# A change to a kernel

A Trainium2 kernel in raw Bass. Each change is traced through the code before it is run; then its result is given, and at the end why.

## The inputs

From the reference program:

~~~python
kernel_name = 'mk_decoder_postln_d1_seqx_r2_1c31dc'
~~~

The reference program's inputs, by name, type and shape:

~~~text
x: float32 [8, 512, 512]
ctx_1024: float32 [8, 512, 512]
L0_attn_qn_w: float32 [512]
L0_attn_qn_b: float32 [512]
L0_attn_q_w: float32 [512, 512]
L0_attn_q_b: float32 [512]
L0_attn_kvn_w: float32 [512]
L0_attn_kvn_b: float32 [512]
L0_attn_kv_w: float32 [512, 1024]
L0_attn_kv_b: float32 [1024]
L0_attn_out_w: float32 [512, 512]
L0_attn_out_b: float32 [512]
L0_attn_ln_w: float32 [32]
L0_attn_ln_b: float32 [32]
L0_attn_rh_w: float32 [512, 1]
L0_attn_rh_b: float32 [1]
L0_xattn_Wq: float32 [512, 512]
L0_xattn_Wk: float32 [512, 512]
L0_xattn_Wv: float32 [512, 512]
L0_ffn_cn_w1: float32 [512, 512]
L0_ffn_cn_b1: float32 [512]
L0_ffn_cn_w2: float32 [512, 256]
L0_ffn_cn_b2: float32 [256]
L0_ffn_cn_w3: float32 [256, 128]
L0_ffn_cn_b3: float32 [128]
L0_ffn_cn_w4: float32 [128, 1]
L0_ffn_cn_b4: float32 [1]
L0_ffn_gc_w1: float32 [512, 256]
L0_ffn_gc_b1: float32 [256]
L0_ffn_gc_w2: float32 [256, 128]
L0_ffn_gc_b2: float32 [128]
L0_ffn_gc_w3: float32 [128, 1]
L0_ffn_gc_b3: float32 [1]
L0_ffn_adaptive_range: float32 [1]
~~~

## The kernel

This version passes the check below. Parts that the changes do not touch are left out, as marked.

~~~python
from contextlib import ExitStack
import numpy as np
import concourse.bass as bass
from concourse import mybir
F32 = mybir.dt.float32
F32R = mybir.dt.float32r
ACT = mybir.ActivationFunctionType
ALU = mybir.AluOpType
AX_X = mybir.AxisListType.X
P = 128
B, S, D = 8, 512, 512
T = S // P
K = D // P
H, HD = 16, 32
G = 4
HG = H // G
GQ = HG * HD
EPS = 1e-5
DVE_STEPS, POOL_STEPS = 55, 40
QS_DONE = tuple(T * HG * min(i + 1, 14) // 14 for i in range(16))
KS_DONE = tuple(T * HG * min(i, 12) // 12 for i in range(16))
PROJECT_DONE = (3, 5, 6, 8, 10, 11, 13, 15, 16, 16, 16, 16, 16, 16, 16, 16)
WEIGH_AT = (5, 8, 11, 14)
TURN_AT, SAVE_AFTER = (9, 11), (2, 4, 7, 9)
OUT_AT, ADD_AFTER, OUT_BANK = (10, 12, 15, 15), (11, 13, 15, 15), (1, 1, 0, 1)
Z_AT, Z_HIGH_AT, Z_LOW_AFTER = (13, 13, 14, 14), (13, 13, 15, 15), (13, 14, 15, 15)
MAX_AT, SAVE_MAX_AT = 14, 14
X_NORM_AT, STATS_AFTER, FINAL_AFTER, SHIFT_AFTER = (5, 6, 7, 8), (6, 8, 10, 12), 6, 12
MEAN_AFTER, VAR_AFTER, SQUARE_AT = (0, 1), (3, 4), (1, 2)
TURN_HIGH_AT, TURN_LOW_AFTER = (10, 12), (11, 13)
NORM_AFTER, ATTN_HIGH_AT, ATTN_LOW_AFTER = (15, 15, 0, 1), 2, 3
SIDES = (1, 0)
ROW = 3 * HD
def counts(value):
    return not isinstance(value, int) or value > 0
def in_registers(eng, *values):
    for value in values:
        if not isinstance(value, int):
            eng.compute_val(value)
def rows(dram, b):
    return dram[bass.ds(b, 1)].rearrange("o (t p) d -> p (o t) d", p=P)
class Steps:
    def __init__(self):
        self.base, self.n = 0, 0
    def next(self):
        self.n += 1
        return self.base + self.n
    def loop(self, i, per):
        self.start, self.per = self.base + self.n, per
        self.base, self.n = self.start + i * per, 0
    def end(self, passes):
        assert self.n == self.per, (self.n, self.per)
        self.base, self.n = self.start + passes * self.per, 0
def within(done, i):
    return range(done[i - 1] if i else 0, done[i])
def attention_phase(nc, x, x1, w):
    ctx = ExitStack()
    with ctx:
        def sb(name, shape, dt=F32):
            return ctx.enter_context(nc.sbuf_tensor("a_" + name, shape, dt))
        def sem(name):
            return ctx.enter_context(nc.semaphore("a_" + name))
        w_hi = sb("w_hi", [P, K, G, 3 * GQ], F32R)
        w_lo = sb("w_lo", [P, K, G, 3 * GQ], F32R)
        wo_hi = sb("wo_hi", [P, K, D], F32R)
        wo_lo = sb("wo_lo", [P, K, D], F32R)
        qkv_bias = sb("qkv_bias", [P, G, 3 * GQ])
        out_bias = sb("out_bias", [P, D])
        rh_w = sb("rh_w", [P, D])
        rh_b = sb("rh_b", [P, 1])
        head_w = sb("head_w", [P, HD])
        head_b = sb("head_b", [P, HD])
        norm_wb = sb("norm_wb", [P, 4, K])
        cos = sb("cos", [P, T, HD // 2])
        sin = sb("sin", [P, T, HD // 2])
        ident = sb("ident", [P, P])
        ones = sb("ones", [P, HD])
        minus_half = sb("minus_half", [P, T * HG])
        z = sb("z", [P, T, D])
        stats = sb("stats", [P, T, 6])
        moments = sb("moments", [P, T, 2])
        rstd_x = sb("rstd_x", [P, T])
        shift_x = sb("shift_x", [P, T])
        per_step = sb("per_step", [P, T])
        eps_next = sb("eps_next", [P, T])
        eps_now = sb("eps_now", [P, T])
        zT_hi = sb("zT_hi", [P, K, S], F32R)
        zT_lo = sb("zT_lo", [P, K, S], F32R)
        qk = sb("qk", [P, T, 2 * HG, HD])
        v = sb("v", [P, G, T, GQ])
        turn = sb("turn", [P, 2, T * HG * HD])
        n = sb("n", [P, 2, T * HG, HD])
        mean = sb("mean", [P, 2, T * HG])
        rstd = sb("rstd", [P, 2, T * HG])
        nT_hi = sb("nT_hi", [P, 2, S], F32R)
        nT_lo = sb("nT_lo", [P, 2, S], F32R)
        stack = sb("stack", [P, 2, 2 * HG, S], F32R)
        neg_max = sb("neg_max", [P, T, ROW + HG])
        probs = sb("probs", [P, 2, HG, S])
        inverse = sb("inverse", [P, S])
        attnT_hi = sb("attnT_hi", [P, G, S], F32R)
        attnT_lo = sb("attnT_lo", [P, G, S], F32R)
        y = sb("y", [P, T, D])
        raw_kv = probs[:, :, :, :].rearrange("p a b c -> p (a b c)").rearrange(
            "p (k c g n) -> p k c g n", k=K, c=2, g=G)
        raw_q = v[:, :, :, :].rearrange("p a b c -> p (a b c)").rearrange("p (k g n) -> p k g n", k=K, g=G)
        raw_out = raw_kv[:, 0:2].rearrange("p k c g n -> p (k c g n)").rearrange("p (k n) -> p k n", k=K)
        def ps(name):
            return ctx.enter_context(nc.psum_tensor("a_" + name, [P, S], F32))
        bank_max = [ps("max0"), ps("max1")]
        bank_exp = [ps("exp0"), ps("exp1")]
        bank_o, bank_sum = ps("o"), ps("sum")
        bank_t = [ps("t0"), ps("t1")]
        load, load_w, load_out = sem("load"), sem("load_w"), sem("load_out")
        const_done, bias_mm, w_high, w_low = sem("const_done"), sem("bias_mm"), sem("w_high"), sem("w_low")
        out_high, split_done = sem("out_high"), sem("split_done")
        x_in, xvar_done, xrstd_done = sem("x_in"), sem("xvar_done"), sem("xrstd_done")
        xshift_done, z_done = sem("xshift_done"), sem("z_done")
        zT_done, zhi_done, zlo_done = sem("zT_done"), sem("zhi_done"), sem("zlo_done")
        qkv_done, qkv_saved = sem("qkv_done"), sem("qkv_saved")
        turned, mean_done, centred, squared = sem("turned"), sem("mean_done"), sem("centred"), sem("squared")
        var_done, n_done = sem("var_done"), sem("n_done")
        nT_done, nThi_done, nTlo_done = sem("nT_done"), sem("nThi_done"), sem("nTlo_done")
        stacked = [sem("stacked%d" % h) for h in range(HG)]
        score_done, max_done = sem("score_done"), sem("max_done")
        maxrow_done, maxrow_saved = sem("maxrow_done"), sem("maxrow_saved")
        keyscore_done, exp_done, pv_done = sem("keyscore_done"), sem("exp_done"), sem("pv_done")
        attn_done, attn_high, attnT_done = sem("attn_done"), sem("attn_high"), sem("attnT_done")
        out_done, y_in, y_biased, y_sum, x1_out = sem("out_done"), sem("y_in"), sem("y_biased"), sem("y_sum"), sem("x1_out")
        dve_step, pool_step = sem("dve_step"), sem("pool_step")
        loads_w = [(raw_q[:, k], w["q_w"].rearrange("(k p) (g n) -> p k g n", p=P, n=GQ)[:, k]) for k in range(K)]
        loads_w += [(raw_kv[:, k, c], w["kv_w"].rearrange("(k p) (c g n) -> p k c g n", p=P, c=2, n=GQ)[:, k, c])
                    for k in range(K) for c in range(2)]
        loads = [(norm_wb[:, :, :], w["norm_wb"])]
        loads += [(qkv_bias[:, :, 0:GQ], w["q_b"].rearrange("(g n) -> g n", g=G).partition_broadcast(P))]
        loads += [(qkv_bias[:, :, (c + 1) * GQ:(c + 2) * GQ],
                   w["kv_b"].rearrange("(c g n) -> c g n", c=2, g=G)[c].partition_broadcast(P)) for c in range(2)]
        loads += [(out_bias[:, :], w["out_b"].partition_broadcast(P)),
                  (rh_w[:, :], w["rh_w"].rearrange("n o -> (n o)").partition_broadcast(P)),
                  (rh_b[:, :], w["rh_b"].partition_broadcast(P))]
        loads += [(head_w[:, :], w["ln_w"].partition_broadcast(P)), (head_b[:, :], w["ln_b"].partition_broadcast(P))]
        loads += [(cos[:, :, :], w["cos"].rearrange("(t p) i -> p t i", p=P)),
                  (sin[:, :, :], w["sin"].rearrange("(t p) i -> p t i", p=P))]
        block = ctx.enter_context(nc.Block())
        def run(eng, unit, steps=None, per=0):
            unit(0, 0, 4, False)
            with eng.Fori(0, B - 2) as b:
                if steps:
                    steps.loop(b, per)
                for g in range(1, G):
                    unit(b, g, 4, True)
                unit(b + 1, 0, 4, True)
            if steps:
                steps.end(B - 2)
            for g in range(1, G):
                unit(B - 2, g, 4, False)
            for g in range(G):
                unit(B - 1, g, G - 1 - g, False)
        @block.sync
        def _(sp):
            def regroup(U, par):
                if counts(U - 1):
                    sp.wait_ge(keyscore_done, T * HG * (U - 1))
                sp.wait_ge(nTlo_done, 2 * U + 2)
                for h in range(HG):
                    src = slice(h * HD, (h + 1) * HD)
                    for j, c, parts in ((h, 0, (nT_hi, nT_lo, nT_hi)), (HG + h, 1, (nT_hi, nT_hi, nT_lo))):
                        for r, part in enumerate(parts):
                            sp.dma_start(stack[r * HD:(r + 1) * HD, par, j, :].bitcast(F32), part[src, c, :].bitcast(F32)).then_inc(stacked[h], 16)
            def unit(b, g, left, more):
                if left >= 2:
                    regroup(G * b + g + 2, g % 2)
                if g == 0 and counts(b):
                    sp.wait_ge(y_sum, T * (b + 1))
                    sp.dma_start(rows(x1, b - 1), y[:, :, :]).then_inc(x1_out, 16)
                if g == 1:
                    if counts(b):
                        sp.wait_ge(x1_out, 16 * b)
                    sp.dma_start(y[:, :, :], rows(x, b)).then_inc(y_in, 16)
                    if more:
                        sp.wait_ge(zT_done, T * (b + 2))
                        sp.dma_start(z[:, :, :], rows(x, b + 2)).then_inc(x_in, 16)
            sp.dma_start(z[:, :, :], rows(x, 0)).then_inc(x_in, 16)
            for dst, src in loads:
                sp.dma_start(dst, src).then_inc(load, 16)
            for dst, src in loads_w:
                sp.dma_start(dst, src).then_inc(load_w, 16)
            sp.wait_ge(zT_done, T)
            sp.dma_start(z[:, :, :], rows(x, 1)).then_inc(x_in, 16)
            sp.wait_ge(w_low, 2 * K)
            sp.wait_ge(bias_mm, 1)
            sp.dma_start(raw_out, w["out_w"].rearrange("(k p) n -> p k n", p=P)).then_inc(load_out, 16)
            regroup(0, 0)
            regroup(1, 1)
            run(sp, unit)
            sp.wait_ge(y_sum, T * (B + 1))
            sp.dma_start(rows(x1, B - 1), y[:, :, :]).then_inc(x1_out, 16)
            sp.wait_ge(x1_out, 16 * B)
        @block.gpsimd
        def _(pool):
            steps = Steps()
            nc.gpsimd.memset(ident[:, :], 0.0).then_inc(pool_step, 1)
            pool.wait_ge(pool_step, steps.next())
            nc.gpsimd.affine_select(out=ident[:, :], in_=ident[:, :], compare_op=ALU.not_equal, fill=1.0,
                                    base=0, pattern=[[-1, P]], channel_multiplier=1).then_inc(const_done, 1)
            nc.gpsimd.memset(ones[:, :], 1.0).then_inc(const_done, 1)
            nc.gpsimd.memset(neg_max[:, :, :], 0.0).then_inc(const_done, 1)
            nc.gpsimd.memset(minus_half[:, :], -0.5).then_inc(pool_step, 1)
            pool.wait_ge(pool_step, steps.next())
            def x_rstd(b):
                pool.wait_ge(xvar_done, b + 1)
                nc.gpsimd.tensor_tensor(rstd_x[:, :], rstd_x[:, :], minus_half[:, 0:T], ALU.pow).then_inc(xrstd_done, 1)
# ... lines 213 to 233 left out
            def wide(a):
                return a.unsqueeze(2).broadcast_to((P, T * HG, HD))
            def centre(U, s):
                c = SIDES[s]
                pool.wait_ge(mean_done, 2 * U + s + 1)
                nc.gpsimd.tensor_tensor(n[:, c], n[:, c], wide(mean[:, c]), ALU.subtract).then_inc(centred, 1)
# ... lines 240 to 253 left out
            def add_bias(b, t):
                pool.wait_ge(y_in, 16 * (b + 1))
                nc.gpsimd.tensor_tensor(y[:, t, :], y[:, t, :], out_bias[:, :], ALU.add).then_inc(y_biased, 1)
            def unit(b, g, left, more):
                U = G * b + g
# ... lines 259 to 290 left out
        def _(dve):
# ... lines 292 to 312 left out
                in_registers(dve, step)
                dve.wait_ge(split_done, 1)
                dve.wait_ge(dve_step, step)
            def x_final(b):
                for t in range(T):
                    last = nc.vector.bn_aggr(moments[:, t, :], stats[:, t, :])
                last.then_inc(dve_step, 1)
                dve.wait_ge(dve_step, steps.next())
                if counts(b):
                    dve.wait_ge(z_done, T * b)
                nc.vector.tensor_scalar(rstd_x[:, :], moments[:, :, 1], 1.0, EPS, ALU.mult, ALU.add).then_inc(xvar_done, 1)
                nc.vector.tensor_scalar(per_step[:, :], per_step[:, :], rh_b[:, 0:1], 0.01, ALU.add, ALU.mult).then_inc(dve_step, 1)
                dve.wait_ge(dve_step, steps.next())
                nc.vector.tensor_scalar(per_step[:, :], per_step[:, :], 0.5, 2.0, ALU.max, ALU.min).then_inc(dve_step, 1)
                dve.wait_ge(dve_step, steps.next())
                nc.vector.tensor_tensor(per_step[:, :], per_step[:, :], per_step[:, :], ALU.mult).then_inc(dve_step, 1)
                dve.wait_ge(dve_step, steps.next())
                nc.vector.reciprocal(per_step[:, :], per_step[:, :]).then_inc(dve_step, 1)
                dve.wait_ge(dve_step, steps.next())
                nc.vector.tensor_scalar(eps_next[:, :], per_step[:, :], EPS, None, ALU.mult).then_inc(dve_step, 1)
                dve.wait_ge(dve_step, steps.next())
            def x_shift(b):
                dve.wait_ge(xrstd_done, b + 1)
                nc.vector.scalar_tensor_tensor(shift_x[:, :], moments[:, :, 0], -1.0, rstd_x[:, :], ALU.mult,
                                               ALU.mult).then_inc(xshift_done, 1)
            def z_low(b, t):
                at = slice(t * P, (t + 1) * P)
                dve.wait_ge(zhi_done, T * b + t + 1)
                nc.vector.tensor_tensor(zT_lo[:, :, at], bank_t[t % 2][:, :].rearrange("p (k n) -> p k n", k=K),
                                        zT_hi[:, :, at].bitcast(F32), ALU.subtract).then_inc(zlo_done, 1)
            def save_qkv(U, g, t):
                dve.wait_ge(qkv_done, T * U + t + 1)
                if t == 0:
                    if counts(U):
                        dve.wait_ge(turned, 2 * U)
                bank = bank_t[t % 2]
                nc.vector.tensor_tensor(qk[:, t].rearrange("p h i -> p (h i)"), bank[:, 0:2 * GQ],
                                        qkv_bias[:, g, 0:2 * GQ], ALU.add)
                nc.vector.tensor_tensor(v[:, g, t, :], bank[:, 2 * GQ:3 * GQ],
                                        qkv_bias[:, g, 2 * GQ:3 * GQ], ALU.add).then_inc(qkv_saved, 1)
            def head_mean(U, s):
                c = SIDES[s]
                dve.wait_ge(turned, 2 * U + s + 1)
                nc.vector.tensor_reduce(mean[:, c], n[:, c], AX_X, ALU.add).then_inc(dve_step, 1)
                dve.wait_ge(dve_step, steps.next())
                nc.vector.tensor_scalar(mean[:, c], mean[:, c], 1.0 / HD, None, ALU.mult).then_inc(mean_done, 1)
            def head_var(U, s, first_of_batch):
                c = SIDES[s]
                if first_of_batch and s == 0:
                    nc.vector.tensor_copy(eps_now[:, :], eps_next[:, :]).then_inc(dve_step, 1)
                    dve.wait_ge(dve_step, steps.next())
                dve.wait_ge(squared, 2 * U + s + 1)
                nc.vector.tensor_reduce(rstd[:, c], turn[:, c, :].rearrange("p (n i) -> p n i", i=HD), AX_X, ALU.add).then_inc(dve_step, 1)
                dve.wait_ge(dve_step, steps.next())
                var = rstd[:, c].rearrange("p (t h) -> p t h", t=T)
                nc.vector.scalar_tensor_tensor(var, var, 1.0 / HD, eps_now[:, :].unsqueeze(2).broadcast_to((P, T, HG)),
                                               ALU.mult, ALU.add).then_inc(var_done, 1)
            def turn_low(U, s, bank):
                c = SIDES[s]
                dve.wait_ge(nThi_done, 2 * U + s + 1)
                nc.vector.tensor_tensor(nT_lo[:, c, :], bank[:, :], nT_hi[:, c, :].bitcast(F32),
                                        ALU.subtract).then_inc(nTlo_done, 1)
            def row_max(U, i):
                h, t = divmod(i, T)
                dve.wait_ge(score_done, T * HG * U + i + 1)
                if i == 0:
                    if counts(U):
                        dve.wait_ge(maxrow_done, U)
                nc.vector.tensor_reduce(neg_max[:, t, ROW + h:ROW + h + 1], bank_max[i % 2][:, :], AX_X, ALU.max,
                                        negate=True).then_inc(max_done, 1)
            def normalise(W, c):
                at = slice(c * P, (c + 1) * P)
                if c == 0:
                    dve.wait_ge(pv_done, T * W + T)
                nc.vector.reciprocal(inverse[:, at], bank_sum[:, at]).then_inc(dve_step, 1)
                dve.wait_ge(dve_step, steps.next())
                last = nc.vector.tensor_tensor(bank_o[:, at], bank_o[:, at], inverse[:, at], ALU.mult)
                if c < T - 1:
                    last.then_inc(dve_step, 1)
                    dve.wait_ge(dve_step, steps.next())
                else:
                    last.then_inc(attn_done, 1)
            def attn_low(W, g):
                dve.wait_ge(attn_high, W + 1)
                nc.vector.tensor_tensor(attnT_lo[:, g, :], bank_o[:, :], attnT_hi[:, g, :].bitcast(F32),
                                        ALU.subtract).then_inc(attnT_done, 1)
            def add_out(b, t):
                dve.wait_ge(y_biased, T * b + t + 1)
                dve.wait_ge(out_done, T * b + t + 1)
                nc.vector.tensor_tensor(y[:, t, :], bank_t[OUT_BANK[t]][:, :], y[:, t, :],
                                        ALU.add).then_inc(y_sum, 1)
            def unit(b, g, left, more):
                U = G * b + g
                for i in range(T * HG):
                    if left >= 1:
                        for m in within(QS_DONE, i):
                            row_max(U + 1, m)
                    for c in range(T):
                        if i == NORM_AFTER[c] and i < 8 and counts(U):
                            normalise(U - 1, c)
                    if i == ATTN_LOW_AFTER and counts(U):
                        attn_low(U - 1, (g - 1) % G)
                    for s in range(2):
                        if left >= 2 and i == MEAN_AFTER[s]:
                            head_mean(U + 2, s)
                        if left >= 2 and i == VAR_AFTER[s]:
                            head_var(U + 2, s, g == 2)
                    if left >= 3 and i in SAVE_AFTER:
                        save_qkv(U + 3, (g + 3) % G, SAVE_AFTER.index(i))
                    for s in range(2):
                        if left >= 2 and i == TURN_LOW_AFTER[s]:
                            turn_low(U + 2, s, bank_t[0 if g == 0 else s])
                    if g == 2 and more and i in STATS_AFTER:
                        x_stats(b + 2, STATS_AFTER.index(i))
                    if g == 3 and more and i == FINAL_AFTER:
                        x_final(b + 2)
                    if g == 3 and more and i == SHIFT_AFTER:
                        x_shift(b + 2)
                    for t in range(2):
                        if g == 0 and counts(b) and i == ADD_AFTER[t]:
                            add_out(b - 1, t)
                    for t in range(T):
                        if g == 0 and left == 4 and i == Z_LOW_AFTER[t]:
                            z_low(b + 1, t)
                    for t in range(2, T):
                        if g == 0 and counts(b) and i == ADD_AFTER[t]:
                            add_out(b - 1, t)
                    for c in range(T):
                        if i == NORM_AFTER[c] and i >= 8:
                            normalise(U, c)
            for t in range(T):
                x_stats(0, t)
            x_final(0)
            x_shift(0)
            for t in range(T):
                z_low(0, t)
            dve.wait_ge(load_w, 16 * len(loads_w))
            for k in range(K):
                dve.wait_ge(w_high, 2 * k + 1)
                nc.vector.scalar_tensor_tensor(w_lo[:, k, :, 0:GQ], raw_q[:, k], norm_wb[:, 0, k:k + 1],
                                               w_hi[:, k, :, 0:GQ].bitcast(F32), ALU.mult, ALU.subtract).then_inc(w_low, 1)
                dve.wait_ge(w_high, 2 * k + 2)
                for c in range(2):
                    at = slice((c + 1) * GQ, (c + 2) * GQ)
                    last = nc.vector.scalar_tensor_tensor(w_lo[:, k, :, at], raw_kv[:, k, c], norm_wb[:, 1, k:k + 1],
                                                          w_hi[:, k, :, at].bitcast(F32), ALU.mult, ALU.subtract)
                last.then_inc(w_low, 1)
            dve.wait_ge(bias_mm, 1)
            for g in range(G):
                bank = (bank_max + [bank_o, bank_sum])[g]
                last = nc.vector.tensor_tensor(qkv_bias[:, g, :], qkv_bias[:, g, :], bank[:, 0:3 * GQ], ALU.add)
            last.then_inc(dve_step, 1)
            dve.wait_ge(dve_step, steps.next())
            for t in range(T):
                save_qkv(0, 0, t)
            for s in range(2):
                head_mean(0, s)
            for t in range(T):
                save_qkv(1, 1, t)
            for s in range(2):
                head_var(0, s, True)
            for t in range(T):
                x_stats(1, t)
            x_final(1)
            for s in range(2):
                turn_low(0, s, bank_t[s])
            for s in range(2):
                head_mean(1, s)
            for t in range(T):
                save_qkv(2, 2, t)
            dve.wait_ge(out_high, 1)
            nc.vector.tensor_tensor(wo_lo[:, :, :], raw_out, wo_hi[:, :, :].bitcast(F32), ALU.subtract).then_inc(w_low, 1)
            x_shift(1)
            for i in range(T * HG):
                row_max(0, i)
                if i in (5, 7):
                    head_var(1, i // 6, False)
            for s in range(2):
                turn_low(1, s, bank_t[s])
            run(dve, unit, steps, DVE_STEPS)
            for c in range(2, T):
                normalise(G * B - 1, c)
            attn_low(G * B - 1, G - 1)
            for t in range(T):
                add_out(B - 1, t)
        @block.scalar
        def _(act):
            def x_norm(b, t):
                act.wait_ge(xshift_done, b + 1)
                nc.scalar.activation(z[:, t, :], z[:, t, :], ACT.Identity, bias=shift_x[:, t:t + 1],
                                     scale=rstd_x[:, t:t + 1]).then_inc(z_done, 1)
            def z_high(b, t):
                at = slice(t * P, (t + 1) * P)
                act.wait_ge(zT_done, T * b + t + 1)
                if counts(G * T * b):
                    act.wait_ge(qkv_done, G * T * b)
                nc.scalar.activation(zT_hi[:, :, at], bank_t[t % 2][:, :].rearrange("p (k n) -> p k n", k=K),
                                     ACT.Copy).then_inc(zhi_done, 1)
            def square(U, s):
                c = SIDES[s]
                act.wait_ge(centred, 2 * U + s + 1)
                nc.scalar.activation(turn[:, c, :], n[:, c].rearrange("p n i -> p (n i)"), ACT.Square).then_inc(squared, 1)
            def turn_high(U, s, bank):
                c = SIDES[s]
                act.wait_ge(nT_done, 2 * U + s + 1)
                if s == 0 and counts(U):
                    for h in range(HG):
                        act.wait_ge(stacked[h], 6 * 16 * U)
                nc.scalar.activation(nT_hi[:, c, :], bank[:, :], ACT.Copy).then_inc(nThi_done, 1)
            def save_max(U, par):
                act.wait_ge(maxrow_done, U + 1)
                nc.scalar.activation(stack[ROW:ROW + HG, par, 0:HG, :],
                                     bank_max[1][ROW:ROW + HG, :].unsqueeze(1).broadcast_to((HG, HG, S)),
                                     ACT.Copy).then_inc(maxrow_saved, 1)
            def exps(U, i):
                kt, h = divmod(i, HG)
                if h == 0 and counts(T * U + kt - 1):
                    act.wait_ge(pv_done, T * U + kt - 1)
                act.wait_ge(keyscore_done, T * HG * U + i + 1)
                nc.scalar.activation(probs[:, kt % 2, h, :], bank_exp[i % 2][:, :], ACT.Exp,
                                     scale=float(1.0 / np.sqrt(np.float32(HD)))).then_inc(exp_done, 1)
            def attn_hi(W, g):
                act.wait_ge(attn_done, W + 1)
                if g == 0 and counts(W):
                    act.wait_ge(out_done, W)
                nc.scalar.activation(attnT_hi[:, g, :], bank_o[:, :], ACT.Copy).then_inc(attn_high, 1)
            def unit(b, g, left, more):
                U = G * b + g
                for i in range(T * HG):
                    for m in within(KS_DONE, i):
                        exps(U, m)
                    if i == ATTN_HIGH_AT and counts(U):
                        attn_hi(U - 1, (g - 1) % G)
                    for s in range(2):
                        if left >= 2 and i == SQUARE_AT[s]:
                            square(U + 2, s)
                        if left >= 2 and i == TURN_HIGH_AT[s]:
                            turn_high(U + 2, s, bank_t[0 if g == 0 else s])
                    for t in range(T):
                        if g == 0 and left == 4 and i == X_NORM_AT[t]:
                            x_norm(b + 1, t)
                        if g == 0 and left == 4 and i == Z_HIGH_AT[t]:
                            z_high(b + 1, t)
                    if i == SAVE_MAX_AT and left >= 1:
                        save_max(U + 1, (g + 1) % 2)
            act.wait_ge(load, 16 * len(loads))
            for t in range(T):
                x_norm(0, t)
            for t in range(T):
                z_high(0, t)
            act.wait_ge(load_w, 16 * len(loads_w))
            for k in range(K):
                nc.scalar.activation(w_hi[:, k, :, 0:GQ], raw_q[:, k], ACT.Copy, scale=norm_wb[:, 0, k:k + 1]).then_inc(w_high, 1)
                for c in range(2):
                    at = slice((c + 1) * GQ, (c + 2) * GQ)
                    last = nc.scalar.activation(w_hi[:, k, :, at], raw_kv[:, k, c], ACT.Copy, scale=norm_wb[:, 1, k:k + 1])
                last.then_inc(w_high, 1)
            for s in range(2):
                square(0, s)
            for s in range(2):
                turn_high(0, s, bank_t[s])
            act.wait_ge(load_out, 16)
            nc.scalar.activation(wo_hi[:, :, :], raw_out, ACT.Copy).then_inc(out_high, 1)
            for s in range(2):
                square(1, s)
            act.wait_ge(split_done, 1)
            save_max(0, 0)
            for s in range(2):
                turn_high(1, s, bank_t[s])
            run(act, unit)
            attn_hi(G * B - 1, G - 1)
        @block.tensor
        def _(pe):
            mm = nc.tensor.matmul
            pe.wait_ge(const_done, 3)
            def transpose_z(b, t):
                pe.wait_ge(z_done, T * b + t + 1)
                for k in range(K):
                    last = nc.tensor.transpose(bank_t[t % 2][:, k * P:(k + 1) * P], z[:, t, k * P:(k + 1) * P], ident[:, :])
                last.then_inc(zT_done, 1)
            def project(U, g, t, k):
                at = slice(t * P, (t + 1) * P)
                bank = bank_t[t % 2][:, 0:3 * GQ]
                mm(bank, zT_hi[:, k, at], w_hi[:, k, g, :], start=k == 0, stop=False)
                mm(bank, zT_hi[:, k, at], w_lo[:, k, g, :], start=False, stop=False)
                last = mm(bank, zT_lo[:, k, at], w_hi[:, k, g, :], start=False, stop=k == K - 1)
                if k == K - 1:
                    last.then_inc(qkv_done, 1)
            def turn_heads(U, s, bank):
                c = SIDES[s]
                pe.wait_ge(n_done, 2 * U + s + 1)
                for t in range(T):
                    last = nc.tensor.transpose(bank[:, t * P:(t + 1) * P],
                                               n[:, c, t * HG:(t + 1) * HG, :].rearrange("p h i -> p (h i)"), ident[:, :])
                last.then_inc(nT_done, 1)
            def query_scores(U, par, i):
                h, t = divmod(i, T)
                if t == 0:
                    pe.wait_ge(stacked[h], 6 * 16 * (U + 1))
                if i == 1 and counts(U):
                    pe.wait_ge(maxrow_saved, U)
                if i >= 2:
                    pe.wait_ge(max_done, T * HG * U + i - 1)
                mm(bank_max[i % 2][:, :], stack[0:ROW, par, h, t * P:(t + 1) * P], stack[0:ROW, par, HG + h, :],
                   start=True, stop=True).then_inc(score_done, 1)
            def transpose_max(U):
                pe.wait_ge(max_done, T * HG * (U + 1))
                for t in range(T):
                    last = nc.tensor.transpose(bank_max[1][0:ROW + HG, t * P:(t + 1) * P], neg_max[:, t, :], ident[:, :])
                last.then_inc(maxrow_done, 1)
            def key_scores(U, par, i):
                kt, h = divmod(i, HG)
                if i == 0:
                    pe.wait_ge(maxrow_saved, U + 1)
                if counts(T * HG * U + i - 1):
                    pe.wait_ge(exp_done, T * HG * U + i - 1)
                mm(bank_exp[i % 2][:, :], stack[0:ROW + HG, par, HG + h, kt * P:(kt + 1) * P],
                   stack[0:ROW + HG, par, h, :], start=True, stop=True).then_inc(keyscore_done, 1)
            def weigh(U, g, kt):
                pe.wait_ge(exp_done, T * HG * U + HG * (kt + 1))
                if kt == 0 and counts(U):
                    pe.wait_ge(attnT_done, U)
                for bank, sums in ((bank_o, False), (bank_sum, True)):
                    for h in range(HG):
                        at = slice(h * HD, (h + 1) * HD)
                        last = mm(bank[at, :], ones[:, :] if sums else v[:, g, kt, at], probs[:, kt % 2, h, :],
                                  start=kt == 0, stop=kt == T - 1, tile_position=(0, h * HD))
                last.then_inc(pv_done, 1)
            def project_out(b, t):
                at = slice(t * P, (t + 1) * P)
                bank = bank_t[OUT_BANK[t]]
                for g in range(G):
                    mm(bank[:, :], attnT_hi[:, g, at], wo_hi[:, g, :], start=g == 0, stop=False)
                    mm(bank[:, :], attnT_hi[:, g, at], wo_lo[:, g, :], start=False, stop=False)
                    last = mm(bank[:, :], attnT_lo[:, g, at], wo_hi[:, g, :], start=False, stop=g == G - 1)
                last.then_inc(out_done, 1)
            def project_item(b, g, left, m):
                U = G * b + g
                t, k = divmod(m, K)
                if k == 0:
                    if t >= 2:
                        pe.wait_ge(qkv_saved, T * (U + 3) + t - 1)
                    elif g == 1:
                        if t == 0:
                            pe.wait_ge(zlo_done, T * (b + 2))
                        if counts(b):
                            pe.wait_ge(y_sum, T * b + 3 + t)
                    else:
                        pe.wait_ge(nTlo_done, 2 * (U + 1) + t + 1)
                project(U + 3, (g + 3) % G, t, k)
            def turn_item(b, g, left, s):
                U = G * b + g
                if g == 0 and s == 1:
                    pe.wait_ge(nTlo_done, 2 * (U + 2) + 1)
                elif left >= 3:
                    pe.wait_ge(qkv_saved, T * (U + 3) + 3 + s)
                else:
                    pe.wait_ge(y_sum, T * b + 3 + s)
                turn_heads(U + 2, s, bank_t[0 if g == 0 else s])
            def out_item(b, left, t):
                U = G * b
                if t == 0:
                    pe.wait_ge(attnT_done, U)
                    pe.wait_ge(qkv_saved, T * (U + 3) + 4)
                elif t == 1:
                    pe.wait_ge(y_sum, T * b + 1)
                elif left == 4:
                    pe.wait_ge(zlo_done, T * (b + 1) + t + 1)
                elif t == 2:
                    pe.wait_ge(nTlo_done, 2 * (U + 2) + 2)
                else:
                    pe.wait_ge(y_sum, T * b + 2)
                project_out(b - 1, t)
            def z_item(b, t):
                U = G * b
                if t == 0:
                    pe.wait_ge(nTlo_done, 2 * (U + 2) + 2)
                elif t >= 2:
                    pe.wait_ge(zlo_done, T * (b + 1) + t - 1)
                elif counts(b):
                    pe.wait_ge(y_sum, T * b + 2)
                else:
                    pe.wait_ge(qkv_saved, T * (U + 3) + 4)
                transpose_z(b + 1, t)
            def unit(b, g, left, more):
                U = G * b + g
                for i in range(T * HG):
                    if left >= 1:
                        for m in within(QS_DONE, i):
                            query_scores(U + 1, (g + 1) % 2, m)
                    if left >= 3:
                        for m in within(PROJECT_DONE, i):
                            project_item(b, g, left, m)
                    for m in within(KS_DONE, i):
                        key_scores(U, g % 2, m)
                    if i in WEIGH_AT:
                        weigh(U, g, WEIGH_AT.index(i))
                    if i == MAX_AT and left >= 1:
                        transpose_max(U + 1)
                    for s in range(2):
                        if left >= 2 and i == TURN_AT[s]:
                            turn_item(b, g, left, s)
                    for t in range(T):
                        if g == 0 and left == 4 and i == Z_AT[t]:
                            z_item(b, t)
                    for t in range(T):
                        if g == 0 and counts(b) and i == OUT_AT[t]:
                            out_item(b, left, t)
            for t in range(T):
                if t >= 2:
                    pe.wait_ge(zlo_done, t - 1)
                transpose_z(0, t)
            pe.wait_ge(load, 16 * len(loads))
            pe.wait_ge(load_w, 16 * len(loads_w))
            for g in range(G):
                bank = (bank_max + [bank_o, bank_sum])[g]
                for c in range(3):
                    for k in range(K):
                        src = raw_q[:, k, g, :] if c == 0 else raw_kv[:, k, c - 1, g, :]
                        row = 2 if c == 0 else 3
                        last = mm(bank[:, c * GQ:(c + 1) * GQ], norm_wb[:, row, k:k + 1].broadcast_to((P, P)), src,
                                  start=k == 0, stop=k == K - 1)
            last.then_inc(bias_mm, 1)
            pe.wait_ge(w_low, 2 * K)
            pe.wait_ge(zlo_done, T)
# ... lines 738 to 763 left out
R_DVE_STEPS = 4
R_STAGES = [
# ... lines 766 to 779 left out
def retention_phase(nc, x1, ctx_in, x2, w):
    with ExitStack() as ctx:
        def sb(name, shape, dt=F32):
            return ctx.enter_context(nc.sbuf_tensor("r_" + name, shape, dt))
        def sem(name):
            return ctx.enter_context(nc.semaphore("r_" + name))
# ... lines 786 to 805 left out
        def ps(name):
            return ctx.enter_context(nc.psum_tensor("r_" + name, [P, S], F32))
# ... lines 808 to 826 left out
        def a_batch(do, b, par, nxt=True):
            ages = {"now": (b, par), "next": (b + 1, 1 - par) if nxt else None}
            for name, age, arg in R_STAGES:
                if ages[age] is not None and name in do:
                    do[name](*ages[age], arg)
        def run(eng, do, split_weights, steps=None, per=0):
            for name, age, arg in R_STAGES:
                if age == "next" and name in do:
                    do[name](0, 0, arg)
            split_weights()
            with eng.Fori(0, B // 2 - 1) as i:
                if steps:
                    steps.loop(i, per)
                a_batch(do, 2 * i, 0)
                a_batch(do, 2 * i + 1, 1)
            if steps:
                steps.end(B // 2 - 1)
            a_batch(do, B - 2, 0)
            a_batch(do, B - 1, 1, False)
        @block.sync
        def _(sp):
            def load_in(b, par, pairs):
                if counts(16 * pairs):
                    sp.wait_ge(x2_out[par], 16 * pairs)
                sp.dma_start(xn[:, par], rows(x1, b)).then_inc(x_in[par], 16)
                if counts(2 * T * b):
                    sp.wait_ge(t_done, 2 * T * b)
                sp.dma_start(cn[:, :, :], rows(ctx_in, b)).then_inc(c_in, 16)
            def store(b, par):
                sp.wait_ge(y_sum, T * b + T)
                sp.dma_start(rows(x2, b), xn[:, par]).then_inc(x2_out[par], 16)
# ... lines 858 to 882 left out
            def x_rstd(b, par, _):
                pool.wait_ge(xvar_done, b + 1)
                nc.gpsimd.tensor_tensor(rstd[:, :], rstd[:, :], minus_half[:, :], ALU.pow).then_inc(xrstd_done, 1)
            def rotate(b, par, j):
                a = part[:, j % 2]
                pool.wait_ge(products, 4 * b + j + 1)
                nc.gpsimd.tensor_tensor(a[:, 0], a[:, 0], a[:, 1], ALU.subtract)
                nc.gpsimd.tensor_tensor(a[:, 2], a[:, 2], a[:, 3], ALU.add).then_inc(turned_kq, 1)
# ... lines 891 to 908 left out
            def normalise_x(b, par, _):
                dve.wait_ge(xrstd_done, b + 1)
                for t in range(T):
                    nc.vector.tensor_scalar(xn[:, par, t, :], xn[:, par, t, :], moments[:, t, 0:1], rstd[:, t:t + 1],
                                            ALU.subtract, ALU.mult).then_inc(x_done, 1)
            def turned(b, par, arg):
                m, t = arg
                at = slice(t * P, (t + 1) * P)
                dve.wait_ge(t_hi, 2 * T * b + T * m + t + 1)
                nc.vector.tensor_tensor(inT_lo[:, m, :, at], bank_in[m][t][:, :].rearrange("p (k n) -> p k n", k=K),
                                        inT_hi[:, m, :, at].bitcast(F32), ALU.subtract).then_inc(t_lo, 1)
# ... lines 920 to 931 left out
            def kq_low(b, par, j):
                m, half = divmod(j, 2)
                dve.wait_ge(kq_hi_done, 4 * b + j + 1)
                for i in range(2):
                    last = nc.vector.tensor_tensor(kq_lo[:, m, 2 * i + half, :], part[:, half, 2 * i],
                                                   kq_hi[:, m, 2 * i + half, :].bitcast(F32), ALU.subtract)
                last.then_inc(kq_lo_done, 1)
            def v_low(b, par, t):
                dve.wait_ge(v_hi_done, T * b + t + 1)
                nc.vector.tensor_tensor(v_lo[:, t, :], bank_t[t % 2][:, :], v_hi[:, t, :].bitcast(F32),
                                        ALU.subtract).then_inc(v_lo_done, 1)
# ... lines 943 to 951 left out
            def scores_low(b, par, mt):
                n = S - mt * P
                dve.wait_ge(s_hi_done, T * b + mt + 1)
                nc.vector.tensor_tensor(s_lo[:, mt, S - n:S], part[:, mt % 2, 0, 0:n],
                                        s_hi[:, mt, S - n:S].bitcast(F32), ALU.subtract).then_inc(s_lo_done, 1)
            def add_out(b, par, t):
                dve.wait_ge(y_done, T * b + t + 1)
                nc.vector.tensor_tensor(xn[:, par, t, :], bank_s[t % 2][:, :], xn[:, par, t, :], ALU.add).then_inc(y_sum, 1)
# ... lines 960 to 996 left out
            def v_high(b, par, t):
                act.wait_ge(v_done, T * b + t + 1)
                if counts(b):
                    act.wait_ge(y_done, T * b)
                nc.scalar.activation(v_hi[:, t, :], bank_t[t % 2][:, :], ACT.Copy).then_inc(v_hi_done, 1)
            def scores_high(b, par, mt):
                n = S - mt * P
                act.wait_ge(s_masked, T * b + mt + 1)
                nc.scalar.activation(s_hi[:, mt, S - n:S], part[:, mt % 2, 0, 0:n], ACT.Copy).then_inc(s_hi_done, 1)
# ... lines 1006 to 1017 left out
        def _(pe):
            mm = nc.tensor.matmul
            def three(bank, a_hi, a_lo, b_hi, b_lo, first, last):
                mm(bank, a_hi, b_hi, start=first, stop=False)
                mm(bank, a_hi, b_lo, start=False, stop=False)
                return mm(bank, a_lo, b_hi, start=False, stop=last)
# ... lines 1024 to 1063 left out
            def scores(b, par, mt):
                l0 = min(mt * P, S // 2)
                at = slice(mt * P, (mt + 1) * P)
                if mt == 0:
# ... lines 1068 to 1094 left out
CYCLES = 3
F_DVE_STEPS = 36
STAGES = [
# ... lines 1098 to 1113 left out
    ("l3_out", "run", 2), ("z", "run", 2), ("l2", "new", (0, 2)), ("l2", "new", (0, 3)), ("y_norm", "old", 0),
    ("normalise", "next", 0), ("couple", "run", 2), ("l2_out", "new", 0), ("gate", "new", 2),
    ("scale", "run", 0)]
def coupling_phase(nc, x2, x3, out, w):
    with ExitStack() as ctx:
        def sb(name, shape, dt=F32):
            return ctx.enter_context(nc.sbuf_tensor("f_" + name, shape, dt))
        def sem(name):
            return ctx.enter_context(nc.semaphore("f_" + name))
# ... lines 1123 to 1154 left out
        def ps(name):
            return ctx.enter_context(nc.psum_tensor("f_" + name, [P, S], F32))
# ... lines 1157 to 1184 left out
        def a_pass(do, **ages):
            for name, age, arg in STAGES:
                if ages.get(age) is not None and name in do:
                    do[name](*ages[age], arg)
        def run_all(eng, do, prepare, steps=None, per=0):
            def two(b):
                return {"run": (b, 1), "new": (b + 1, 0), "next": (b + 2, 1), "old": (b - 1, 0)}, \
                       {"run": (b + 1, 0), "new": (b + 2, 1), "next": (b + 3, 0), "old": (b, 1)}
            if "load" in do:
                do["load"](0, 0, 0)
            if "normalise" in do:
                do["normalise"](0, 0, 0)
            prepare()
            a_pass(do, new=(0, 0), next=(1, 1))
# ... lines 1199 to 1213 left out
            def load_x(b):
                in_registers(sp, T * b, 16 * b)
                if counts(b):
                    sp.wait_ge(t_done, T * b)
                    sp.wait_ge(x_out, 16 * b)
                sp.dma_start(xn[:, :, :], rows(x2, b)).then_inc(x_in, 16)
            def store_x(b):
                sp.wait_ge(x_done, T * b + T)
                sp.dma_start(rows(x3, b), xn[:, :, :]).then_inc(x_out, 16)
            def reload_x(b):
                in_registers(sp, 16 * (b + 1), b)
                sp.wait_ge(x_out, 16 * (b + 1))
                if counts(b):
                    sp.wait_ge(yvar_done, b)
                sp.dma_start(xf[:, :, :], rows(x3, b)).then_inc(xf_in, 16)
            def store_y(b):
                sp.wait_ge(y_done, T * b + T)
                sp.dma_start(rows(out, b), y[:, :, :]).then_inc(y_out, 16)
# ... lines 1232 to 1257 left out
            def load_x(b, par, _):
                pool.wait_ge(xvar_done, b + 1)
                nc.gpsimd.tensor_tensor(rstd[:, :], rstd[:, :], minus_half[:, :], ALU.pow).then_inc(xrstd_done, 1)
# ... lines 1261 to 1269 left out
            def y_moments(b, par, _):
                pool.wait_ge(yvar_done, b + 1)
                nc.gpsimd.tensor_tensor(yrstd[:, :], yrstd[:, :], minus_half[:, :], ALU.pow).then_inc(yrstd_done, 1)
            run_all(pool, {"load": load_x, "mix": mix, "y_moments": y_moments}, lambda: None)
        @block.vector
        def _(dve):
            steps = Steps()
            def lower(lo, a, hi):
                return nc.vector.tensor_tensor(lo, a, hi.bitcast(F32), ALU.subtract)
            def split(hi, lo, a):
                nc.vector.tensor_copy(hi, a).then_inc(dve_step, 1)
                dve.wait_ge(dve_step, steps.next())
                return lower(lo, a, hi)
# ... lines 1283 to 1292 left out
            def load_x(b, par, _):
                dve.wait_ge(x_in, 16 * (b + 1))
                for t in range(T):
                    last = nc.vector.bn_stats(stats[:, t, :], xn[:, t, :])
                last.then_inc(dve_step, 1)
                moments_of(stats, moments, rstd, xvar_done)
            def normalise(b, par, _):
                dve.wait_ge(xrstd_done, b + 1)
                for t in range(T):
                    nc.vector.tensor_scalar(xn[:, t, :], xn[:, t, :], moments[:, t, 0:1], rstd[:, t:t + 1],
                                            ALU.subtract, ALU.mult).then_inc(x_done, 1)
# ... lines 1304 to 1314 left out
            def first_out(b, par, j):
                dve.wait_ge(first_hi, K * b + j + 1)
                lower(h1_lo[:, par, j, :], full1[:, j % 2, :], h1_hi[:, par, j, :]).then_inc(first_lo, 1)
            def gate(b, par, step):
                if step == 2:
                    dve.wait_ge(g_act, 3 * b + 3)
                    nc.vector.tensor_scalar(base[:, par:par + 1], gtanh[:, :], derived[:, 3:4], 0.1, ALU.mult, ALU.add).then_inc(base_done, 1)
# ... lines 1322 to 1334 left out
            def mixed_out(b, par, arg):
                c, j = arg
                dve.wait_ge(mix_hi, 2 * K * b + K * (c - 1) + j + 1)
                lower(h1_lo[:, par, j, :], full_mix[:, j % 2, :], h1_hi[:, par, j, :]).then_inc(mix_lo, 1)
            def l2_out(b, par, c):
                for m in range(2):
                    dve.wait_ge(l2_hi, 2 * (CYCLES * b + c) + m + 1)
                    lower(h2_lo[:, m, :], full2[:, m, :], h2_hi[:, m, :]).then_inc(l2_lo, 1)
            def l3_out(b, par, c):
                dve.wait_ge(l3_hi, CYCLES * b + c + 1)
                lower(h3_lo[:, :], full3[:, :], h3_hi[:, :]).then_inc(l3_lo, 1)
# ... lines 1346 to 1387 left out
            def shift_y(b, par, _):
                dve.wait_ge(yrstd_done, b + 1)
                nc.vector.scalar_tensor_tensor(yshift[:, :], ymoments[:, :, 0], -1.0, yrstd[:, :], ALU.mult, ALU.mult).then_inc(yshift_done, 1)
# ... lines 1391 to 1405 left out
            run_all(dve, {"load": load_x, "turned": turned, "first_out": first_out, "gate": gate, "mix": mix,
                          "mixed": mixed_out, "l2_out": l2_out, "l3_out": l3_out, "couple": couple,
                          "scale": take_scale, "y": add_twist, "normalise": normalise, "y_norm": shift_y}, split_weights, steps, F_DVE_STEPS)
        @block.scalar
        def _(act):
            def turned(b, par, t):
                at = slice(t * P, (t + 1) * P)
                act.wait_ge(t_done, T * b + t + 1)
                if counts(K * (b - 1)):
                    act.wait_ge(second_done, K * (b - 1))
                nc.scalar.activation(xT_hi[:, par, :, at], bank_w[t % 3][:, :].rearrange("p (k n) -> p k n", k=K),
                                     ACT.Copy).then_inc(t_hi, 1)
            def gelu(full, hi, bank, bias):
                nc.scalar.activation(full, bank, ACT.Gelu, bias=biases[:, bias:bias + 1])
                return nc.scalar.activation(hi, bank, ACT.Gelu, bias=biases[:, bias:bias + 1])
# ... lines 1421 to 1431 left out
            def second_out(b, par, j):
                act.wait_ge(second_done, K * b + j + 1)
                if counts(2 * K * (b - 1)):
                    act.wait_ge(product_done, 2 * K * (b - 1))
                nc.scalar.activation(tw[:, par, j, :], bank_w[(T + K + j) % 3][:, :], ACT.Copy).then_inc(second_saved, 1)
# ... lines 1437 to 1468 left out
            def l3_out(b, par, c):
                act.wait_ge(l3_done, CYCLES * b + c + 1)
                if counts(CYCLES * b + c):
                    act.wait_ge(l3_lo, CYCLES * b + c)
                    act.wait_ge(z_done, CYCLES * b + c)
                gelu(full3[:, :], h3_hi[:, :], bank_3[:, :], 6).then_inc(l3_hi, 1)
            def couple(b, par, c):
                act.wait_ge(z_done, CYCLES * b + c + 1)
                if counts(CYCLES * b + c):
                    act.wait_ge(coupled, CYCLES * b + c)
                nc.scalar.activation(coupling[:, :], bank_z[:, :], ACT.Tanh, bias=derived[:, 0:1], scale=0.5).then_inc(tanh_done, 1)
# ... lines 1480 to 1486 left out
            def y_norm(b, par, _):
                act.wait_ge(yshift_done, b + 1)
                for t in range(T):
                    nc.scalar.activation(y[:, t, :], y[:, t, :], ACT.Identity, bias=yshift[:, t:t + 1],
                                         scale=yrstd[:, t:t + 1]).then_inc(y_done, 1)
# ... lines 1492 to 1495 left out
        def _(pe):
            mm = nc.tensor.matmul
            TWIST = (K + 1, 3, 0, K)
            def three(bank, a_hi, a_lo, b_hi, b_lo, first, last):
                mm(bank, a_hi, b_hi, start=first, stop=False)
                mm(bank, a_lo, b_hi, start=False, stop=False)
                return mm(bank, a_hi, b_lo, start=False, stop=last)
# ... lines 1503 to 1522 left out
            def second(b, par, j):
                pe.wait_ge(first_saved, K * b + min(j + 2, K))
                if j == 3:
                    pe.wait_ge(second_saved, K * b + 1)
# ... lines 1527 to 1588 left out
def decoder_layer(nc, x, ctx_in, x1, x2, out, attn, xattn, ffn):
    attention_phase(nc, x, x1, attn)
    retention_phase(nc, x1, ctx_in, x2, xattn)
    coupling_phase(nc, x2, x1, out, ffn)
# ... lines 1593 to 1610 left out
def decay_table():
    ahead = np.arange(S)[None, :] - np.arange(P)[:, None]
    return np.where(ahead >= 0, 0.96875 ** np.maximum(ahead, 0).astype(np.float64), 0.0).astype(np.float32)
def kernel(**inputs):
# ... lines 1615 to 1618 left out
    def dram(name, a):
        arrays[name] = np.ascontiguousarray(a)
        return nc.dram_tensor(name, arrays[name].shape, mybir.dt.from_np(arrays[name].dtype), kind="ExternalInput").ap()
    def given(prefix, names):
        return {n: dram(prefix + n, np.asarray(inputs[prefix + n])) for n in names.split()}
    def by_partition(prefix, names):
        return np.concatenate([np.asarray(inputs[prefix + n]).reshape(-1, P) for n in names.split()]).T
# ... lines 1626 to 1635 left out
    x1 = nc.dram_tensor("x1", (B, S, D), F32, kind="Internal").ap()
    x2 = nc.dram_tensor("x2", (B, S, D), F32, kind="Internal").ap()
    out = nc.dram_tensor("out", (B, S, D), F32, kind="ExternalOutput").ap()
# ... lines 1639 to 1641 left out
~~~

## The check

Each version is built for the chip and then run in the instruction-level simulator with its race detector on. The run must end, and the outputs must be finite and agree with the reference within bounds. A version can fail by a data race, a semaphore race, a deadlock, NaN or inf, wrong values, a read of memory that it has not written, or a refusal by the build. The simulator fills memory that was never written with NaN and refuses most reads of bytes that still belong to an earlier tile.

## Change 1, to the kernel above

~~~diff
--- before.py
+++ after.py
@@ -17,18 +17,18 @@
 GQ = HG * HD
 EPS = 1e-5
 DVE_STEPS, POOL_STEPS = 55, 40
-QS_DONE = tuple(T * HG * min(i + 1, 14) // 14 for i in range(16))
-KS_DONE = tuple(T * HG * min(i, 12) // 12 for i in range(16))
-PROJECT_DONE = (3, 5, 6, 8, 10, 11, 13, 15, 16, 16, 16, 16, 16, 16, 16, 16)
-WEIGH_AT = (5, 8, 11, 14)
-TURN_AT, SAVE_AFTER = (9, 11), (2, 4, 7, 9)
-OUT_AT, ADD_AFTER, OUT_BANK = (10, 12, 15, 15), (11, 13, 15, 15), (1, 1, 0, 1)
+KS_DONE = tuple(8 * min(i + 1, 10) // 5 for i in range(16))
+QS_DONE = tuple(8 * max(min(i - 4, 10), 0) // 5 for i in range(16))
+PROJECT_DONE = (3, 5, 7, 8, 9, 11, 12, 13, 15, 16, 16, 16, 16, 16, 16, 16)
+WEIGH_AT = (4, 6, 9, 11)
+TURN_AT, SAVE_AFTER = (10, 12), (2, 4, 7, 10)
+OUT_AT, ADD_AFTER, OUT_BANK = (11, 13, 15, 15), (12, 13, 15, 15), (1, 1, 0, 1)
 Z_AT, Z_HIGH_AT, Z_LOW_AFTER = (13, 13, 14, 14), (13, 13, 15, 15), (13, 14, 15, 15)
-MAX_AT, SAVE_MAX_AT = 14, 14
-X_NORM_AT, STATS_AFTER, FINAL_AFTER, SHIFT_AFTER = (5, 6, 7, 8), (6, 8, 10, 12), 6, 12
+MAX_AT, SAVE_MAX_AT = 15, 15
+X_NORM_AT, STATS_AFTER, FINAL_AFTER, SHIFT_AFTER = (10, 10, 11, 11), (0, 1, 2, 3), 3, 12
 MEAN_AFTER, VAR_AFTER, SQUARE_AT = (0, 1), (3, 4), (1, 2)
 TURN_HIGH_AT, TURN_LOW_AFTER = (10, 12), (11, 13)
-NORM_AFTER, ATTN_HIGH_AT, ATTN_LOW_AFTER = (15, 15, 0, 1), 2, 3
+NORM_AFTER, ATTN_HIGH_AT, ATTN_LOW_AFTER = (12, 13, 15, 0), 1, 1
 SIDES = (1, 0)
 ROW = 3 * HD
 def counts(value):
@@ -490,8 +490,7 @@
             for s in range(2):
                 turn_low(1, s, bank_t[s])
             run(dve, unit, steps, DVE_STEPS)
-            for c in range(2, T):
-                normalise(G * B - 1, c)
+            normalise(G * B - 1, T - 1)
             attn_low(G * B - 1, G - 1)
             for t in range(T):
                 add_out(B - 1, t)
@@ -548,13 +547,13 @@
                             square(U + 2, s)
                         if left >= 2 and i == TURN_HIGH_AT[s]:
                             turn_high(U + 2, s, bank_t[0 if g == 0 else s])
+                    if i == SAVE_MAX_AT and left >= 1:
+                        save_max(U + 1, (g + 1) % 2)
                     for t in range(T):
                         if g == 0 and left == 4 and i == X_NORM_AT[t]:
                             x_norm(b + 1, t)
                         if g == 0 and left == 4 and i == Z_HIGH_AT[t]:
                             z_high(b + 1, t)
-                    if i == SAVE_MAX_AT and left >= 1:
-                        save_max(U + 1, (g + 1) % 2)
             act.wait_ge(load, 16 * len(loads))
             for t in range(T):
                 x_norm(0, t)
~~~

### Trace

1. The hunks in order.
 - Schedule constants: the key-score and query-score paces swap character. `PROJECT_DONE`, `WEIGH_AT`, `TURN_AT`, `SAVE_AFTER`, `OUT_AT`, `ADD_AFTER`, `MAX_AT`, `SAVE_MAX_AT`, `X_NORM_AT`, `STATS_AFTER`, `FINAL_AFTER`, `NORM_AFTER`, `ATTN_HIGH_AT` and `ATTN_LOW_AFTER` move. `Z_AT`, `Z_HIGH_AT`, `Z_LOW_AFTER` and the turn-high/low places stay. This touches the issue order on the tensor, vector and scalar queues for all eight banks.
 - Vector tail: `for c in range(2, T)` becomes a single `normalise(G * B - 1, T - 1)`.
 - Scalar `unit`: `save_max` moves ahead of `x_norm` and `z_high`.

2. The tables, by hand, with T*HG = 16.
 - `KS_DONE` = 1,3,4,6,8,9,11,12,14,16,16...
 - `QS_DONE` = 0,0,0,0,0,1,3,4,6,8,9,11,12,14,16,16.
 - Both reach 16, so every item is issued once. `PROJECT_DONE` also reaches 16, at i=9.

3. Does the key side still move? `weigh` 0 at i=4 waits for 4 exps, and 8 key scores are issued by then. `exps` m=8 waits `pv_done` 4U+1, given by that `weigh`. Key score 9 (i=6) waits 8 exps, and key score 10 waits 9; both are reachable. `exps` m=12 waits `pv_done` 4U+2, from `weigh` 1 at i=6. Key score 14 (i=9) waits 13 exps, also reachable. `weigh` 2 and 3 at i=9 and i=11 need 12 and 16 exps, with 16 key scores issued by i=9. No cycle here.

4. Normalising. c=0,1,2 run at i=12,13,15 through `i >= 8`, and c=3 runs at i=0 through `normalise(U - 1, c)`. c=0 waits `pv_done` 4U+4, from `weigh` 3 at i=11. `attn_hi` and `attn_low` at i=1 follow c=3, which increments `attn_done`. The next `weigh` 0 waits `attnT_done` U before writing `bank_o`. The last unit issues c=0,1,2, and the tail issues c=3 only. Steps per unit stay at 2+2+2+1=7, so the 55-step count is unaffected by this move.

5. Batch statistics. `x_stats(b + 2)` at g=2, i=0..3 needs z loaded by the sync queue in its g=1 unit. That load waits for `zT_done` of g=0 and for a regroup needing `turn_low` at g=1, i=13, all earlier on the vector queue. `eps_now` copies `eps_next` at g=2, i=3, and `x_final(b + 2)` rewrites `eps_next` only at g=3, i=3. `x_final` waits `z_done` T*(b+2), produced by `x_norm(b + 1)` at g=0. The body of `x_stats` is left out, so what it writes besides `stats` is not judged.

6. Projection in `bank_t`. t=0 ends at i=1 and is saved at i=2. t=1 ends at i=3, saved i=4. t=2 starts at i=4 with `qkv_saved` +1, ends i=6, saved i=7. t=3 starts at i=7 with +2, ends i=9, saved i=10. `turn_item` s=0 at i=10 waits +3 (saved at i=7) when g is not 0. s=1 at i=12 waits +4 for g=1, or `nTlo_done` for g=0, where `turn_low` 0 comes at i=11. These close.

7. Query side. `transpose_max` at i=15 follows query score 15 at i=14 on the same queue and waits all 16 `max_done`. `save_max` at i=15 waits `maxrow_done`, and `key_scores` 0 of the next unit waits `maxrow_saved`. On the scalar queue `save_max` now precedes z_high 2 and 3 at i=15. On the tensor queue `transpose_max` precedes the i=15 out items, and nothing it waits for needs those z copies.

8. The g=0 unit with `left == 4` and b=1, the first where `counts(b)` holds. This is `unit(b + 1, 0, 4, True)` on the loop's first trip. The question is in what order bank 1 is handed over. Tensor queue items:
 - i=11: `out_item` 0, with `OUT_BANK[0]` = 1.
 - i=13: two loops apply. The printed `unit` has the `Z_AT` loop first and the `OUT_AT` loop second.
 - `Z_AT[0]` = `Z_AT[1]` = 13, and `OUT_AT[1]` is now 13 where it was 12.
 So at i=13 the queue issues `z_item` 0, then `z_item` 1, then `out_item` 1.

9. What `z_item` 1 waits for: `elif counts(b): pe.wait_ge(y_sum, T * b + 2)`. The scale of `y_sum` must be fixed first. `add_out` increments it once per t, so after `add_out(b-1, 0)` the visible increments total 4(b-1)+1. The closing wait is `pe`-independent: `sp.wait_ge(y_sum, T * (B + 1))` after only 4B visible increments. So the passing code has an offset of T from a left-out line. A larger offset would let that store run before its last additions. Hence after `add_out(b-1, 0)` the value is T*b+1, matching the wait in `out_item` 1. With b=1 that is 5, and `z_item` 1 wants 6.

10. Who makes it 6? `add_out(0, 1)` on the vector queue at i=13, which first does `dve.wait_ge(out_done, T * b + t + 1)`, here 2. The second `out_done` comes from `project_out(0, 1)` inside `out_item` 1. That stands behind `z_item` 1 on the tensor queue. Could the tensor queue go around the wait? The Trainium skill's PSUM page says matmuls start and complete in program order; only weight loads are pulled ahead, so the later projection does not pass the blocked transpose. The cycle is `z_item` 1 → `y_sum` 6 → `add_out` 1 → `out_done` 2 → `out_item` 1 → `z_item` 1.

11. Does another branch break it? Unit (0,0) takes the `else` of `z_item` because `counts(0)` is false, so it passes. For b=1 the condition is met, as b+1 is a loop expression and `counts` returns true. Before the change `OUT_AT[1]` = 12 put `out_item` 1 ahead of both z items, and out items 2 and 3 at 15 lie after i=14.

12. Weighing. The paces, normalising, statistics and bank hand-overs examined close on their waits. One cycle is met on every schedule at unit g=0 of batch 1, before any output of later batches and without needing timing luck. The remaining doubt is the left-out origin of the T offset in `y_sum`, which the printed final wait fixes. The forecast is a hang in the attention phase.

Verdict before the run: it deadlocks (chance of passing: 3 in 100).

### Result

The version deadlocked.

~~~text
DeadlockException: Deadlock detected!
simulate(): machine quiescent with 7 timeline(s) still parked — deadlock:
  Core 0: PE waits for DVE, DVE waits for PE.
  The program has branches, so an instruction said to be still to come may never run.
  Core 0: PE is stuck at I-5178 (RegisterAlu, just before kernel.py:590): a_y_sum (Sem145) is 5 and must be >= 6. DVE I-2153 (TensorTensor, kernel.py:402) adds 1 on each pass of its loop, and DVE is stuck in that loop at I-2179; 11 more instructions would add to it.
  Core 0: DVE is stuck at I-2179 (TensorTensor, kernel.py:402): a_out_done (Sem142) is 1 and must be >= 2. PE I-5146 (Matmult, kernel.py:646) adds 1 on each pass of its loop, and PE is stuck in that loop at I-5178; 11 more instructions would add to it.
  Core 0: ACT is stuck at I-3314 (EventSemaphore, just before kernel.py:508): a_zT_done (Sem114) is 9 and must be >= 10. PE I-5175 (Matmult, kernel.py:590) adds 1 on each pass of its loop, and PE is stuck in that loop at I-5178; 3 more instructions would add to it.
  Core 0: PL is stuck at I-643 (TensorTensor, kernel.py:239): a_mean_done (Sem120) is 14 and must be >= 15. DVE I-1483 (TensorScalarPtr, kernel.py:358) adds 1 on each pass of its loop, and DVE is stuck in that loop at I-2179; 17 more instructions would add to it.
  Core 0: SP is stuck at I-327 (DMACopy, kernel.py:175): a_y_sum (Sem145) is 5 and must be >= 8. DVE I-2153 (TensorTensor, kernel.py:402) adds 1 on each pass of its loop, and DVE is stuck in that loop at I-2179; 11 more instructions would add to it.
~~~

## Trying a fix

Steps 8 to 10 of the trace found this. PE stands before line 590 with `a_y_sum` 5 of 6, and DVE at line 402 with `a_out_done` 1 of 2. `OUT_AT[1]` = 13 set it off. `out_item` 1 must precede `z_item` 1, so only that place moves.

~~~diff
--- before.py
+++ after.py
@@ -23,5 +23,5 @@
 WEIGH_AT = (4, 6, 9, 11)
 TURN_AT, SAVE_AFTER = (10, 12), (2, 4, 7, 10)
-OUT_AT, ADD_AFTER, OUT_BANK = (11, 13, 15, 15), (12, 13, 15, 15), (1, 1, 0, 1)
+OUT_AT, ADD_AFTER, OUT_BANK = (11, 12, 15, 15), (12, 13, 15, 15), (1, 1, 0, 1)
 Z_AT, Z_HIGH_AT, Z_LOW_AFTER = (13, 13, 14, 14), (13, 13, 15, 15), (13, 14, 15, 15)
 MAX_AT, SAVE_MAX_AT = 15, 15
~~~

`out_item` 1 now comes at i=12, after `turn_item` 1, and waits only for `add_out` 0, which DVE reaches at i=12. `add_out` 1 at i=13 then gives `z_item` 1 its `y_sum`, and bank 1 is free. The turns at 10 and 12 use bank 0 here. No count or space changes. The main risk is a second fault of the moved schedule in left-out lines, such as the `x_stats` body or Pool's places. Chance of passing: 86 in 100.

The patched version passed the check.

The run confirms that moving `OUT_AT[1]` alone is enough for the simulator; the patched version was not run on a chip. The patch cures the fault by ordering `out_item` 1 before `z_item` 1, and gives up only the change's move of `out_item` 1 from 12 to 13. "so only that place moves" is a choice, not a necessity: a later `Z_AT[1]` would also put the projection first (not run).

## Why change 1 failed

An item queued behind a wait cannot supply that wait; at i = 13 the `Z_AT` loop stands before the `OUT_AT` loop in the tensor `unit`. Before the change `OUT_AT[1]` was 12 and both first z places were 13, which kept the supplier in front. The Trainium skill's PSUM page adds that matmuls start and complete in program order, so a chip would hang too (not run).

The trace in hindsight. Steps 8 to 10 decided it and hold.

Step 5, "all earlier on the vector queue", is false: `zT_done` is raised by the tensor transposes.

Step 6, "waits +3 (saved at i=7) when g is not 0" and "+4 for g=1", is false for the last batch: at g = 1 `left` is 2 and `turn_item` waits `y_sum` for `T * b + 3 + s`. The +3 wait also holds at g = 0 for s = 0, where `left` is at least 3.

Step 9 rested on a left-out line for the offset of T in `y_sum`. The reported count after one `add_out` settles it. The patched version differs in one table entry, so its pass tests the hand-over of bank 1 together with the rest of the moved schedule.

To carry over. When a schedule table moves an item, write out the order of that engine's queue, with the order of the loops in `unit` deciding within one slot. Check that no item waits, directly or through another engine, for a count that an item queued behind it must produce. Do this for each set of branches that `unit` can take: the first batch, the first where `counts(b)` holds, and the last ones, where `left` is smaller.
